# Per-batch output normalisation moved from VectorE to ScalarE, with three rotating output banks

A Trainium2 kernel in raw Bass, reviewed for correctness before it was run.

## The reference

~~~python
import numpy as np
import jax
import jax.numpy as jnp
def _softmax(x, axis=-1):
    return jax.nn.softmax(x, axis=axis)
def _gelu(x):
    return jax.nn.gelu(x, approximate=True)
def _silu(x):
    return jax.nn.silu(x)
def _sigmoid(x):
    return jax.nn.sigmoid(x)
def _layernorm(x, axis=-1, eps=1e-05):
    m = jnp.mean(x, axis=axis, keepdims=True)
    v = jnp.var(x, axis=axis, keepdims=True)
    return (x - m) / jnp.sqrt(v + eps)
def _scatter_add(tgt, idx, src, axis=0):
    return tgt.at[idx].add(src)
def _segment_sum(src, seg, n):
    return jax.ops.segment_sum(src, seg, n)
kernel_name = 'mk_conv_seq_d1_conv_nhwc256_r4_55cb96'
def setup_inputs(seed: int=0):
    np.random.seed(seed)
    _w = jnp.asarray
    def _rec_inputs():
        import jax
        import jax.numpy as jnp
        _gk = jax.random.key(seed)
        x = 7.22e-05 + 1 * jax.random.normal(jax.random.fold_in(_gk, 1), (8, 16, 16, 64), jnp.float32)
        return x
    x = _rec_inputs()
    def _L0_conv_setup():
        import jax, jax.numpy as jnp
        import numpy as np
        def _l2n(v, eps=1e-12):
            return v / (jnp.linalg.norm(v) + eps)
        def _sn(W, u):
            v = _l2n(W.T @ u)
            u_new = _l2n(W @ v)
            v = jax.lax.stop_gradient(v)
            u_new = jax.lax.stop_gradient(u_new)
            sigma = u_new @ (W @ v)
            return W / sigma
        def _conv1x1(x, W, b, u):
            return jnp.einsum('bhwc,cd->bhwd', x, _sn(W, u)) + b
        key = jax.random.key(seed)
        ks = jax.random.split(key, 14)
        B, H, W, C = (8, 16, 16, 64)
        Cq = C // 8
        s = lambda fan_in: 1.0 / np.sqrt(fan_in)
        return {'x': jax.random.normal(ks[0], (B, H, W, C), jnp.float32), 'Wf': jax.random.normal(ks[1], (C, Cq), jnp.float32) * s(C), 'bf': jnp.zeros((Cq,), jnp.float32), 'uf': jax.random.normal(ks[2], (C,), jnp.float32), 'Wg': jax.random.normal(ks[3], (C, Cq), jnp.float32) * s(C), 'bg': jnp.zeros((Cq,), jnp.float32), 'ug': jax.random.normal(ks[4], (C,), jnp.float32), 'Wh': jax.random.normal(ks[5], (C, C), jnp.float32) * s(C), 'bh': jnp.zeros((C,), jnp.float32), 'uh': jax.random.normal(ks[6], (C,), jnp.float32), 'Wc': jax.random.normal(ks[7], (C, C), jnp.float32) * s(C), 'bc': jnp.zeros((C,), jnp.float32), 'uc': jax.random.normal(ks[8], (C,), jnp.float32), 'gamma': jnp.float32(0.7)}
    _L0_conv_all = _L0_conv_setup()
    _L0_conv_in = {k: v for k, v in _L0_conv_all.items() if k in ('Wf', 'bf', 'uf', 'Wg', 'bg', 'ug', 'Wh', 'bh', 'uh', 'Wc', 'bc', 'uc', 'gamma')}
    del _L0_conv_all
    return {'x': x, 'L0_conv_Wf': _L0_conv_in['Wf'], 'L0_conv_bf': _L0_conv_in['bf'], 'L0_conv_uf': _L0_conv_in['uf'], 'L0_conv_Wg': _L0_conv_in['Wg'], 'L0_conv_bg': _L0_conv_in['bg'], 'L0_conv_ug': _L0_conv_in['ug'], 'L0_conv_Wh': _L0_conv_in['Wh'], 'L0_conv_bh': _L0_conv_in['bh'], 'L0_conv_uh': _L0_conv_in['uh'], 'L0_conv_Wc': _L0_conv_in['Wc'], 'L0_conv_bc': _L0_conv_in['bc'], 'L0_conv_uc': _L0_conv_in['uc'], 'L0_conv_gamma': _L0_conv_in['gamma']}
def reference(x, L0_conv_Wf, L0_conv_bf, L0_conv_uf, L0_conv_Wg, L0_conv_bg, L0_conv_ug, L0_conv_Wh, L0_conv_bh, L0_conv_uh, L0_conv_Wc, L0_conv_bc, L0_conv_uc, L0_conv_gamma):
    import jax
    import jax.numpy as jnp
    def _L0_conv_ref(x, Wf, bf, uf, Wg, bg, ug, Wh, bh, uh, Wc, bc, uc, gamma):
        import jax, jax.numpy as jnp
        import numpy as np
        def _l2n(v, eps=1e-12):
            return v / (jnp.linalg.norm(v) + eps)
        def _sn(W, u):
            v = _l2n(W.T @ u)
            u_new = _l2n(W @ v)
            v = jax.lax.stop_gradient(v)
            u_new = jax.lax.stop_gradient(u_new)
            sigma = u_new @ (W @ v)
            return W / sigma
        def _conv1x1(x, W, b, u):
            return jnp.einsum('bhwc,cd->bhwd', x, _sn(W, u)) + b
        B, H, W, C = x.shape
        N = H * W
        flat = lambda t: t.reshape(B, N, t.shape[-1])
        f = flat(_conv1x1(x, Wf, bf, uf))
        g = flat(_conv1x1(x, Wg, bg, ug))
        h = flat(_conv1x1(x, Wh, bh, uh))
        s = jnp.einsum('bqd,bkd->bqk', g, f)
        beta = jax.nn.softmax(s, axis=-1)
        o = jnp.einsum('bqk,bkc->bqc', beta, h)
        o = o.reshape(B, H, W, C)
        o = _conv1x1(o, Wc, bc, uc)
        return gamma * o + x
    def _gn(v, G=32, eps=1e-05):
        B_, H_, W_, C_ = v.shape
        g = v.reshape(B_, H_, W_, G, C_ // G)
        m = jnp.mean(g, axis=(1, 2, 4), keepdims=True)
        s = jnp.var(g, axis=(1, 2, 4), keepdims=True)
        return ((g - m) / jnp.sqrt(s + eps)).reshape(v.shape)
    def _ln_c(v, eps=1e-06):
        m = jnp.mean(v, axis=-1, keepdims=True)
        s = jnp.var(v, axis=-1, keepdims=True)
        return (v - m) / jnp.sqrt(s + eps)
    def _ln_t(v, eps=1e-05):
        m = jnp.mean(v, axis=-1, keepdims=True)
        s = jnp.var(v, axis=-1, keepdims=True)
        return (v - m) / jnp.sqrt(s + eps)
    def _to_tokens(v):
        B_, H_, W_, C_ = v.shape
        return v.reshape(B_, H_ * W_, C_)
    def _from_tokens(t, like):
        return t.reshape(like.shape)
    x = _L0_conv_ref(x, L0_conv_Wf, L0_conv_bf, L0_conv_uf, L0_conv_Wg, L0_conv_bg, L0_conv_ug, L0_conv_Wh, L0_conv_bh, L0_conv_uh, L0_conv_Wc, L0_conv_bc, L0_conv_uc, L0_conv_gamma)
    return x
_drawn_inputs = setup_inputs
def setup_inputs(seed=0):
    import zlib
    import numpy as np
    out = dict(_drawn_inputs(seed))
    spreads = {'L0_conv_bf': (0.0, 0.8),
     'L0_conv_bg': (0.0, 0.369),
     'L0_conv_bh': (0.0, 0.1),
     'L0_conv_bc': (0.0, 0.1)}
    factors = {'L0_conv_uh': 3.383, 'L0_conv_uc': 3.322}
    for name, (base, spread) in spreads.items():
        noise = np.random.default_rng([zlib.crc32(name.encode()), seed]).standard_normal(out[name].shape)
        drawn = base * np.exp(spread * noise) if base else spread * noise
        out[name] = jnp.asarray(drawn.astype(out[name].dtype))
    for name, factor in factors.items():
        out[name] = (out[name] * factor).astype(out[name].dtype)
    return out
~~~

## The kernel before

This version passed the check below.

~~~python
from contextlib import ExitStack
import numpy as np
import concourse.bass as bass
from concourse import mybir
P = 128
B, N, C, D = 8, 256, 64, 8
CHUNKS = 2
SETS = B // CHUNKS
PAIRS = SETS // 2
J = N // P
ROWS = P // SETS
BLOCKS = ROWS // D
V1 = C + 1
EPS = 1e-12
F32 = mybir.dt.float32
F32R = mybir.dt.float32r
ALU = mybir.AluOpType
ACT = mybir.ActivationFunctionType
AX_X = mybir.AxisListType.X
COLS = {}
_at = 0
for _name, _n in (("w_fg", D), ("w_hc", C), ("u_fg", 1), ("u_hc", 1), ("norm_rhs", 8), ("half", 2), ("b_h", 1),
                  ("w_g", 2 * ROWS), ("w_f", 2 * ROWS), ("bias_g", 1), ("bias_f", 1), ("neg_level_g", 1),
                  ("neg_level_f", 1), ("gamma", 1), ("w_hT", P), ("b_c", C)):
    COLS[_name] = (_at, _at + _n)
    _at += _n
NCONST = _at
NORM_CONST = COLS["w_g"][0]
def attention(nc, xt, x, consts, out):
    x_tok = x.rearrange("(s c) (p j) f -> c p s (j f)", c=CHUNKS, j=J)
    out_tok = out.rearrange("(s c) (p j) f -> c p s (j f)", c=CHUNKS, j=J)
    with ExitStack() as ctx:
        def sb(name, shape, dt=F32):
            return ctx.enter_context(nc.sbuf_tensor(name, shape, dt))
        def bank(name):
            return ctx.enter_context(nc.psum_tensor(name, [P, 512], F32))
        def sem(name):
            return ctx.enter_context(nc.semaphore(name))
        cst = sb("cst", [P, NCONST])
        x_t = sb("x_t", [P, CHUNKS, PAIRS, N])
        x_sb = sb("x_sb", [P, CHUNKS, SETS, J, C])
        y = sb("y", [P, 2])
        junk = sb("junk", [P, D + C])
        twice_norm = sb("twice_norm", [P, 2, 4])
        root = sb("root", [P, 8])
        recip_root = sb("recip_root", [P, 8])
        newton = sb("newton", [P, 8])
        r_y = sb("r_y", [P, 2, 2])
        r_w = sb("r_w", [P, 2, 2])
        r_w1 = sb("r_w1", [P, 2, 2])
        inv_sigma = sb("inv_sigma", [P, 2, 2])
        inv_hc = sb("inv_hc", [P, 1])
        v_scale = sb("v_scale", [P, 1])
        bh_wc_row = sb("bh_wc_row", [P, C])
        bias_row = sb("bias_row", [P, C])
        bias_out = sb("bias_out", [P, C])
        w_v = sb("w_v", [P, 2, C])
        gf = sb("gf", [P, CHUNKS, 2, N])
        gf_hi = sb("gf_hi", [P, CHUNKS, 2, N], F32R)
        g_op = sb("g_op", [P, CHUNKS, N], F32R)
        f_lv = sb("f_lv", [P, CHUNKS, N], F32R)
        ident = sb("ident", [P, P])
        neg_ones = sb("neg_ones", [P, P], F32R)
        v_sb = sb("v_sb", [P, CHUNKS, PAIRS, J, 2, V1])
        row_max = sb("row_max", [P, B, J])
        max_diag = sb("max_diag", [P, 2, J, P], F32R)
        p_t = sb("p_t", [P, 3, J, N])
        r_sum = sb("r_sum", [P, B, J])
        o_sb = sb("o_sb", [P, B, J, C])
        one = nc.const_aps.tensor(1.0, [P, 1], mybir.dt.bfloat16)
        table_out = sb("table_out", [P, 2])
        ps_norm = bank("ps_norm")
        ps_gf = [bank("ps_gf0"), bank("ps_gf1")]
        ps_s = [bank("ps_s0"), bank("ps_s1")]
        ps_st = [bank("ps_st0"), bank("ps_st1")]
        ps_v = bank("ps_v")
        def const(name, lo=0, hi=P):
            a, b = COLS[name]
            return cst[lo:hi, a:b]
        norm_consts_in = sem("norm_consts_in")
        consts_in = sem("consts_in")
        xt_in = [sem("xt_in0"), sem("xt_in1")]
        x_in = [sem("x_in0"), sem("x_in1")]
        zeros_set = sem("zeros_set")
        ident_zero = sem("ident_zero")
        ident_set = sem("ident_set")
        ones_set = sem("ones_set")
        t_ready = sem("t_ready")
        y_ready = sem("y_ready")
        norm_rhs_ready = sem("norm_rhs_ready")
        norms_ready = sem("norms_ready")
        roots_ready = sem("roots_ready")
        sigma_step = sem("sigma_step")
        sigma_ready = sem("sigma_ready")
        v_scale_ready = sem("v_scale_ready")
        bias_step = sem("bias_step")
        bias_ready = sem("bias_ready")
        x_bias_ready = sem("x_bias_ready")
        wv_ready = sem("wv_ready")
        bh_wc_ready = sem("bh_wc_ready")
        bh_wc_scaled = sem("bh_wc_scaled")
        wv_copied = sem("wv_copied")
        gf_ready = sem("gf_ready")
        g_copied = [sem(f"g_copied{c}") for c in range(CHUNKS)]
        f_copied = [sem(f"f_copied{c}") for c in range(CHUNKS)]
        g_hi_ready = [sem(f"g_hi_ready{c}") for c in range(CHUNKS)]
        f_hi_ready = [sem(f"f_hi_ready{c}") for c in range(CHUNKS)]
        g_ready = [sem(f"g_ready{c}") for c in range(CHUNKS)]
        f_level_ready = [sem(f"f_level_ready{c}") for c in range(CHUNKS)]
        v_ready = sem("v_ready")
        v_copied = sem("v_copied")
        scores_ready = sem("scores_ready")
        max_ready = sem("max_ready")
        diag_ready = sem("diag_ready")
        scores_t_ready = sem("scores_t_ready")
        probs_ready = sem("probs_ready")
        out_ready = sem("out_ready")
        recip_ready = sem("recip_ready")
        scaled = sem("scaled")
        summed = sem("summed")
        last_done = sem("last_done")
        stored = sem("stored")
        block = ctx.enter_context(nc.Block())
        def set_rows(s):
            return slice(ROWS * s, ROWS * s + ROWS)
        def values(ps):
            return ps[:, :].rearrange("p (a j e f) -> p a j e f", a=PAIRS, j=J, e=2)
        norm_rhs = const("norm_rhs").rearrange("p (n a) -> p n a", n=2)
        squares = ps_norm[:, 256:264]
        bh_wc = ps_st[1][:, 0:C]
        def outputs(k):
            return ps_gf[k % 2][:, 0:2 * J * V1].rearrange("p (b j f) -> p b j f", b=2, j=J)
        def output(i, j):
            if i == B - 1:
                return [ps_norm, ps_v][j][:, 0:V1]
            return outputs(i // 2)[:, i % 2, j]
        @block.sync
        def _(sp):
            sp.dma_start(cst[:, 0:NORM_CONST], consts[:, 0:NORM_CONST]).then_inc(norm_consts_in, 16)
            sp.dma_start(cst[:, NORM_CONST:], consts[:, NORM_CONST:]).then_inc(consts_in, 16)
            sp.dma_start(x_t[:, 1], xt[:, 1]).then_inc(xt_in[1], 16)
            for c in range(CHUNKS):
                sp.dma_start(x_sb[:, c].rearrange("p s j f -> p s (j f)"), x_tok[c]).then_inc(x_in[c], 16)
            for k in range(B // 2 - 1):
                c, s = divmod(2 * k, SETS)
                sp.wait_ge(summed, k + 1)
                sp.dma_start(out_tok[c][:, s:s + 2],
                             o_sb[:, 2 * k:2 * k + 2].rearrange("p b j f -> p b (j f)")).then_inc(stored, 16)
            for i in (B - 2, B - 1):
                sp.wait_ge(last_done, J * (i - (B - 2)) + J)
                sp.dma_start(out_tok[i // SETS][:, i % SETS],
                             o_sb[:, i].rearrange("p j f -> p (j f)")).then_inc(stored, 16)
            sp.wait_ge(stored, 16 * (B // 2 + 1))
        @block.gpsimd
        def _(pool):
            pool.memset(ident[:, :], 0.0).then_inc(ident_zero, 1)
            pool.wait_ge(ident_zero, 1)
            pool.affine_select(out=ident[:, :], in_=ident[:, :], compare_op=ALU.not_equal, fill=1.0, base=0,
                               pattern=[[-1, P]], channel_multiplier=1).then_inc(ident_set, 1)
            pool.memset(v_sb[:, :, :, :, :, C:V1], 1.0).then_inc(ones_set, 1)
            pool.wait_ge(consts_in, 16)
            pool.wait_ge(sigma_ready, 1)
            pool.tensor_tensor(inv_hc[:, :], inv_sigma[:, 1, 0:1], inv_sigma[:, 1, 1:2], ALU.mult).then_inc(bias_step, 1)
            pool.wait_ge(bias_step, 1)
            pool.tensor_tensor(v_scale[:, :], inv_hc[:, :], const("gamma"), ALU.mult).then_inc(v_scale_ready, 1)
            pool.wait_ge(bh_wc_scaled, 1)
            pool.tensor_tensor(bias_row[:, :], bh_wc_row[:, :], const("b_c"), ALU.add).then_inc(bias_step, 1)
            pool.wait_ge(bias_step, 2)
            pool.tensor_scalar(bias_out[:, :], bias_row[:, :], const("gamma"), None, ALU.mult).then_inc(bias_ready, 1)
            pool.wait_ge(bias_ready, 1)
            for c in range(CHUNKS):
                pool.wait_ge(x_in[c], 16)
                xs = x_sb[:, c].rearrange("p s j f -> p (s j) f")
                pool.tensor_tensor(xs, xs, bias_out[:, :].unsqueeze(1).to_broadcast([P, SETS * J, C]),
                                   ALU.add).then_inc(x_bias_ready, 1)
            for k in range(B // 2 - 1):
                c, s = divmod(2 * k, SETS)
                pool.wait_ge(scaled, k + 1)
                pool.wait_ge(x_bias_ready, c + 1)
                pool.tensor_tensor(o_sb[:, 2 * k:2 * k + 2], o_sb[:, 2 * k:2 * k + 2], x_sb[:, c, s:s + 2],
                                   ALU.add).then_inc(summed, 1)
        @block.scalar
        def _(act):
            act.dma_start(x_t[:, 0], xt[:, 0]).then_inc(xt_in[0], 16)
            act.activation(table_out[:, 0:1], one, ACT.Sqrt)
            act.wait_ge(norms_ready, 1)
            act.activation(root[:, :], squares, ACT.Sqrt).then_inc(roots_ready, 1)
            act.activation(table_out[:, 1:2], one, ACT.Exp)
            act.wait_ge(wv_ready, 1)
            act.wait_ge(zeros_set, 1)
            for e in range(2):
                act.activation(w_v[C * e:C * e + C, e, :], ps_v[C * e:C * e + C, 0:C], ACT.Copy).then_inc(wv_copied, 1)
            act.wait_ge(sigma_ready, 1)
            def project(c, name, n, w):
                act.wait_ge(gf_ready, c + 1)
                act.activation(gf[:, c, n], ps_gf[c][:, N * n:N * n + N], ACT.Identity, bias=const(name),
                               scale=inv_sigma[:, 0, w:w + 1]).then_inc([g_copied, f_copied][n][c], 1)
            def first_part(c, n):
                act.wait_ge([g_copied, f_copied][n][c], 1)
                act.activation(gf_hi[:, c, n], gf[:, c, n], ACT.Copy).then_inc([g_hi_ready, f_hi_ready][n][c], 1)
            def copy_values(c):
                act.wait_ge(v_ready, c + 1)
                act.wait_ge(v_scale_ready, 1)
                act.activation(v_sb[:, c, :, :, :, 0:C], values([ps_v, ps_norm][c]), ACT.Copy,
                               scale=v_scale[:, 0:1]).then_inc(v_copied, 1)
            project(0, "bias_g", 0, 1)
            act.wait_ge(bh_wc_ready, 1)
            act.activation(bh_wc_row[:, :], bh_wc, ACT.Copy, scale=inv_sigma[:, 1, 1:2]).then_inc(bh_wc_scaled, 1)
            first_part(0, 0)
            project(1, "bias_f", 1, 0)
            first_part(1, 1)
            project(1, "bias_g", 0, 1)
            first_part(1, 0)
            copy_values(0)
            for i in range(B):
                act.wait_ge(scores_t_ready, i + 1)
                if i >= 3:
                    act.wait_ge(out_ready, J * (i - 2))
                act.activation(p_t[:, i % 3].rearrange("p j n -> p (j n)"), ps_st[i % 2][:, :],
                               ACT.Exp).then_inc(probs_ready, 1)
                if i == 1:
                    copy_values(1)
        @block.vector
        def _(dve):
            dve.memset(w_v[:, :, :], 0.0).then_inc(zeros_set, 1)
            dve.memset(neg_ones[:, :].bitcast(F32), -1.0).then_inc(zeros_set, 1)
            dve.wait_ge(t_ready, 1)
            dve.wait_ge(norm_consts_in, 16)
            for n, (name, lo, w) in enumerate((("w_fg", 0, D), ("w_hc", D, C))):
                dve.tensor_tensor_reduce(junk[:, lo:lo + w], ps_norm[:, lo:lo + w], const(name), 1.0, 0.0, ALU.mult,
                                         ALU.add, y[:, n:n + 1]).then_inc(y_ready, 1)
            dve.wait_ge(y_ready, 2)
            dve.tensor_tensor(norm_rhs[:, :, 0:2], const("half").unsqueeze(1).to_broadcast([P, 2, 2]),
                              y[:, :].unsqueeze(2).to_broadcast([P, 2, 2]), ALU.mult).then_inc(norm_rhs_ready, 1)
            dve.wait_ge(roots_ready, 1)
            dve.reciprocal(recip_root[:, :], root[:, :]).then_inc(sigma_step, 1)
            dve.wait_ge(sigma_step, 1)
            dve.tensor_tensor(newton[:, :], squares, recip_root[:, :], ALU.mult).then_inc(sigma_step, 1)
            dve.wait_ge(sigma_step, 2)
            dve.tensor_tensor(twice_norm[:, :, :].rearrange("p n a -> p (n a)"), newton[:, :], root[:, :],
                              ALU.add).then_inc(sigma_step, 1)
            dve.wait_ge(sigma_step, 3)
            dve.reciprocal(r_y[:, :, :], twice_norm[:, :, 0:2]).then_inc(sigma_step, 1)
            dve.wait_ge(sigma_step, 4)
            dve.scalar_tensor_tensor(out=r_w[:, :, :], in0=twice_norm[:, :, 2:4], scalar=2 * EPS, in1=r_y[:, :, :],
                                     op0=ALU.add, op1=ALU.mult).then_inc(sigma_step, 1)
            dve.wait_ge(sigma_step, 5)
            dve.tensor_scalar(r_w1[:, :, :], r_w[:, :, :], EPS, 1.0, ALU.mult, ALU.add).then_inc(sigma_step, 1)
            dve.wait_ge(sigma_step, 6)
            dve.tensor_tensor(inv_sigma[:, :, :], r_w1[:, :, :], r_w[:, :, :], ALU.mult).then_inc(sigma_ready, 1)
            dve.wait_ge(sigma_ready, 1)
            def split_f(c):
                dve.wait_ge(f_hi_ready[c], 1)
                dve.scalar_tensor_tensor(out=f_lv[:, c], in0=gf_hi[:, c, 1].bitcast(F32), scalar=const("neg_level_f"),
                                         in1=gf[:, c, 1], op0=ALU.mult, op1=ALU.add).then_inc(f_level_ready[c], 1)
            def split_g(c):
                dve.wait_ge(g_hi_ready[c], 1)
                dve.scalar_tensor_tensor(out=g_op[:, c], in0=gf_hi[:, c, 0].bitcast(F32), scalar=const("neg_level_g"),
                                         in1=gf[:, c, 0], op0=ALU.mult, op1=ALU.add).then_inc(g_ready[c], 1)
            dve.wait_ge(gf_ready, 1)
            dve.wait_ge(consts_in, 16)
            dve.tensor_scalar(gf[:, 0, 1], ps_st[0][:, 0:N], inv_sigma[:, 0, 0:1], const("bias_f"), ALU.mult,
                              ALU.add).then_inc(f_copied[0], 1)
            dve.wait_ge(f_copied[0], 1)
            dve.tensor_copy(gf_hi[:, 0, 1], gf[:, 0, 1]).then_inc(f_hi_ready[0], 1)
            split_f(0)
            split_g(0)
            def maxima(i):
                dve.wait_ge(scores_ready, i + 1)
                dve.tensor_reduce(row_max[:, i], ps_s[i % 2][:, :].rearrange("p (j n) -> p j n", j=J), AX_X,
                                  ALU.max).then_inc(max_ready, 1)
            def diagonal(i):
                dve.wait_ge(max_ready, i + 1)
                if i >= 2:
                    dve.wait_ge(scores_t_ready, i - 1)
                dve.tensor_tensor(max_diag[:, i % 2], ident[:, :].unsqueeze(1).to_broadcast([P, J, P]),
                                  row_max[:, i].unsqueeze(2).to_broadcast([P, J, P]), ALU.mult).then_inc(diag_ready, 1)
            def finish(k):
                dve.wait_ge(out_ready, J * (2 * k + 2))
                dve.reciprocal(r_sum[:, 2 * k:2 * k + 2], outputs(k)[:, :, :, C]).then_inc(recip_ready, 1)
                dve.wait_ge(recip_ready, k + 1)
                dve.tensor_tensor(o_sb[:, 2 * k:2 * k + 2], outputs(k)[:, :, :, 0:C],
                                  r_sum[:, 2 * k:2 * k + 2].unsqueeze(3).to_broadcast([P, 2, J, C]),
                                  ALU.mult).then_inc(scaled, 1)
            dve.wait_ge(ident_set, 1)
            maxima(0)
            for i in range(B):
                diagonal(i)
                if i == 0:
                    split_f(1)
                if i == 1:
                    split_g(1)
                if i + 1 < B:
                    maxima(i + 1)
                if i % 2 == 1 and i >= 3:
                    finish(i // 2 - 1)
            dve.wait_ge(x_bias_ready, CHUNKS)
            for i in (B - 2, B - 1):
                for j in range(J):
                    dve.wait_ge(out_ready, J * i + (J if i < B - 1 else j + 1))
                    dve.reciprocal(r_sum[:, i, j:j + 1], output(i, j)[:, C:V1]).then_inc(recip_ready, 1)
                    dve.wait_ge(recip_ready, B // 2 - 1 + J * (i - (B - 2)) + j + 1)
                    dve.scalar_tensor_tensor(out=o_sb[:, i, j], in0=output(i, j)[:, 0:C],
                                             scalar=r_sum[:, i, j:j + 1], in1=x_sb[:, i // SETS, i % SETS, j],
                                             op0=ALU.mult, op1=ALU.add).then_inc(last_done, 1)
        @block.tensor
        def _(pe):
            mm = nc.tensor.matmul
            for _ in range(WARM):
                mm(ps_s[0][:, 0:256], one.to_broadcast([P, P]), one.to_broadcast([P, 256]),
                   start=True, stop=True)
            pe.wait_ge(norm_consts_in, 16)
            for lo in (0, C):
                rows = (lo, lo + C)
                for u, w, col, n in (("u_fg", "w_fg", 0, D), ("u_hc", "w_hc", D, C)):
                    last = mm(ps_norm[lo:lo + C, col:col + n], const(u, *rows).to_broadcast([C, C]), const(w, *rows),
                              start=True, stop=True)
            last.then_inc(t_ready, 1)
            def project(c):
                pe.wait_ge(xt_in[c], 16)
                for n, w in enumerate(("w_g", "w_f")):
                    for a in range(PAIRS):
                        ps = ps_st[0][:, 0:N] if (c, n) == (0, 1) else ps_gf[c][:, N * n:N * n + N]
                        last = mm(ps[2 * ROWS * a:2 * ROWS * (a + 1)], const(w), x_t[:, c, a],
                                  start=True, stop=True)
                last.then_inc(gf_ready, 1)
            def values_of(c):
                if c == 0:
                    pe.wait_ge(wv_copied, 2)
                else:
                    pe.wait_ge(sigma_step, 2)
                ps = values([ps_v, ps_norm][c])
                for a in range(PAIRS):
                    for j in range(J):
                        last = mm(ps[:, a, j].rearrange("p e f -> p (e f)"), x_t[:, c, a, P * j:P * j + P],
                                  w_v[:, :, :].rearrange("p e f -> p (e f)"), start=True, stop=True)
                last.then_inc(v_ready, 1)
            def scores(i):
                c, s = divmod(i, SETS)
                pe.wait_ge(g_ready[c], 1)
                pe.wait_ge(f_level_ready[c], 1)
                if i >= 2:
                    pe.wait_ge(max_ready, i - 1)
                for j in range(J):
                    last = mm(ps_s[i % 2][:, N * j:N * j + N], g_op[set_rows(s), c, P * j:P * j + P], f_lv[set_rows(s), c],
                              start=True, stop=True)
                last.then_inc(scores_ready, 1)
            def scores_t_bank(i):
                return ps_st[i % 2][:, :].rearrange("p (k n) -> p k n", k=J)
            def scores_t(i):
                c, s = divmod(i, SETS)
                if i >= 2:
                    pe.wait_ge(probs_ready, i - 1)
                ps = scores_t_bank(i)
                for k in range(J):
                    mm(ps[:, k], f_lv[set_rows(s), c, P * k:P * k + P], g_op[set_rows(s), c], start=(k == 0), stop=False,
                       skip_group_check=True)
            def subtract_maxima(i):
                pe.wait_ge(diag_ready, i + 1)
                for j in range(J):
                    last = mm(scores_t_bank(i)[:, :, P * j:P * j + P], neg_ones[:, :],
                              max_diag[:, i % 2, j].unsqueeze(1).to_broadcast([P, J, P]), start=False,
                              stop=(j == J - 1), skip_group_check=True)
                last.then_inc(scores_t_ready, 1)
            def attend(i):
                c, s = divmod(i, SETS)
                a, e = divmod(s, 2)
                pe.wait_ge(probs_ready, i + 1)
                pe.wait_ge(v_copied, c + 1)
                if i % 2 == 0:
                    if i >= 4:
                        pe.wait_ge(scaled, i // 2 - 1)
                    else:
                        pe.wait_ge(g_copied[i // 2], 1)
                        pe.wait_ge(f_copied[i // 2], 1)
                if i == 0:
                    pe.wait_ge(ones_set, 1)
                for j in range(J):
                    for k in range(J):
                        for h in range(2):
                            at = P * j + C * h
                            last = mm(output(i, j)[C * h:C * h + C], p_t[:, i % 3, k, at:at + C],
                                      v_sb[:, c, a, k, e], start=(k == 0), stop=(k == J - 1))
                    last.then_inc(out_ready, 1)
            pe.wait_ge(norm_rhs_ready, 1)
            for n in range(2):
                last = mm(squares[:, 4 * n:4 * n + 4], y[:, n:n + 1].to_broadcast([P, P]), norm_rhs[:, n],
                          start=True, stop=True)
            last.then_inc(norms_ready, 1)
            pe.wait_ge(consts_in, 16)
            project(0)
            mm(ps_v[:, 0:C], const("w_hT", C, P), const("w_hc", C, P), start=True, stop=True).then_inc(wv_ready, 1)
            mm(bh_wc, const("b_h", C, P).to_broadcast([C, P]), const("w_hc", C, P), start=True,
               stop=True).then_inc(bh_wc_ready, 1)
            project(1)
            values_of(0)
            pe.wait_ge(zeros_set, 2)
            scores(0)
            scores(1)
            scores_t(0)
            values_of(1)
            scores(2)
            pe.wait_ge(bh_wc_scaled, 1)
            for i in range(B):
                subtract_maxima(i)
                if i >= 1:
                    attend(i - 1)
                if i + 1 < B:
                    scores_t(i + 1)
                if i + 3 < B:
                    scores(i + 3)
            attend(B - 1)
WARM = 15
def pack_constants(Wf, bf, uf, Wg, bg, ug, Wh, bh, uh, Wc, bc, uc, gamma):
    z = np.zeros((P, NCONST), np.float32)
    def col(name):
        return z[:, COLS[name][0]:COLS[name][1]]
    col("w_fg")[:C], col("w_fg")[C:] = Wf, Wg
    col("w_hc")[:C], col("w_hc")[C:] = Wh, Wc
    col("u_fg")[:, 0] = np.concatenate([uf, ug])
    col("u_hc")[:, 0] = np.concatenate([uh, uc])
    for n, u in enumerate((uf, ug, uh, uc)):
        col("norm_rhs")[C * (n % 2):C * (n % 2) + C, 4 * (n // 2) + 2 + n % 2] = u
    col("half")[:C, 0] = 1.0
    col("half")[C:, 1] = 1.0
    col("bias_g")[:, 0] = np.tile(bg, P // D)
    col("bias_f")[:, 0] = np.tile(bf, P // D)
    part = np.arange(P) // D % BLOCKS
    col("neg_level_g")[:, 0] = np.where(part // 2 == 1, -1.0, 0.0)
    col("neg_level_f")[:, 0] = np.where(part % 2 == 1, -1.0, 0.0)
    col("gamma")[:] = gamma
    col("b_h")[C:, 0] = bh
    for e in range(2):
        rows, cols = slice(C * e, C * e + C), slice(ROWS * e, ROWS * e + ROWS)
        col("w_g")[rows, cols] = np.tile(Wg, (1, BLOCKS))
        col("w_f")[rows, cols] = np.tile(Wf, (1, BLOCKS))
        col("w_hT")[C:, C * e:C * e + C] = Wh.T
    col("b_c")[:] = bc
    return z
def kernel(**inputs):
    import numpy as _np
    import concourse.bacc as _bacc
    from concourse.bass_utils import run_bass_kernel_spmd as _run
    a = {k.replace("L0_conv_", ""): _np.asarray(v) for k, v in inputs.items()}
    x = a.pop("x")
    shape = x.shape
    xt = x.reshape(PAIRS, 2, CHUNKS, P, J, C).transpose(1, 5, 2, 0, 4, 3).reshape(P, CHUNKS, PAIRS, N)
    arrays = {"in_xt": _np.ascontiguousarray(xt), "in_x": _np.ascontiguousarray(x.reshape(B, N, C)),
              "in_consts": pack_constants(**a)}
    nc = _bacc.Bacc("TRN2", target_bir_lowering=False, num_devices=1)
    args = [nc.dram_tensor(k, v.shape, F32, kind="ExternalInput").ap() for k, v in arrays.items()]
    out = nc.dram_tensor("out", (B, N, C), F32, kind="ExternalOutput").ap()
    attention(nc, *args, out)
    r = _run(nc, [arrays], core_ids=[0])
    return r.results[0]["out"].reshape(shape)
~~~

## The change

The change normalises the attention output one batch at a time instead of in pairs. VectorE only inverts the softmax sums (`invert_sums`), and ScalarE multiplies by them in `scale(i)` as it copies each batch out of PSUM. The outputs rotate over three banks, `OUT_BANKS = (ps_gf[0], ps_gf[1], ps_v)`. The last two batches keep the fused scale-and-add on VectorE to shorten the tail.

~~~diff
--- before.py
+++ after.py
@@ -73,8 +73,9 @@
         ps_gf = [bank("ps_gf0"), bank("ps_gf1")]
         ps_s = [bank("ps_s0"), bank("ps_s1")]
         ps_st = [bank("ps_st0"), bank("ps_st1")]
         ps_v = bank("ps_v")
+        OUT_BANKS = (ps_gf[0], ps_gf[1], ps_v)
         def const(name, lo=0, hi=P):
             a, b = COLS[name]
             return cst[lo:hi, a:b]
         norm_consts_in = sem("norm_consts_in")
@@ -127,14 +128,14 @@
             return ps[:, :].rearrange("p (a j e f) -> p a j e f", a=PAIRS, j=J, e=2)
         norm_rhs = const("norm_rhs").rearrange("p (n a) -> p n a", n=2)
         squares = ps_norm[:, 256:264]
         bh_wc = ps_st[1][:, 0:C]
-        def outputs(k):
-            return ps_gf[k % 2][:, 0:2 * J * V1].rearrange("p (b j f) -> p b j f", b=2, j=J)
         def output(i, j):
-            if i == B - 1:
-                return [ps_norm, ps_v][j][:, 0:V1]
-            return outputs(i // 2)[:, i % 2, j]
+            if (i, j) == (B - 1, 0):
+                return ps_norm[:, 0:V1]
+            return OUT_BANKS[i % len(OUT_BANKS)][:, V1 * j:V1 * j + V1]
+        def out_sums(i):
+            return OUT_BANKS[i % len(OUT_BANKS)][:, 0:J * V1].rearrange("p (j f) -> p j f", j=J)[:, :, C]
         @block.sync
         def _(sp):
             sp.dma_start(cst[:, 0:NORM_CONST], consts[:, 0:NORM_CONST]).then_inc(norm_consts_in, 16)
             sp.dma_start(cst[:, NORM_CONST:], consts[:, NORM_CONST:]).then_inc(consts_in, 16)
@@ -174,9 +175,9 @@
                 pool.tensor_tensor(xs, xs, bias_out[:, :].unsqueeze(1).to_broadcast([P, SETS * J, C]),
                                    ALU.add).then_inc(x_bias_ready, 1)
             for k in range(B // 2 - 1):
                 c, s = divmod(2 * k, SETS)
-                pool.wait_ge(scaled, k + 1)
+                pool.wait_ge(scaled, 2 * k + 2)
                 pool.wait_ge(x_bias_ready, c + 1)
                 pool.tensor_tensor(o_sb[:, 2 * k:2 * k + 2], o_sb[:, 2 * k:2 * k + 2], x_sb[:, c, s:s + 2],
                                    ALU.add).then_inc(summed, 1)
         @block.scalar
@@ -202,8 +203,13 @@
                 act.wait_ge(v_ready, c + 1)
                 act.wait_ge(v_scale_ready, 1)
                 act.activation(v_sb[:, c, :, :, :, 0:C], values([ps_v, ps_norm][c]), ACT.Copy,
                                scale=v_scale[:, 0:1]).then_inc(v_copied, 1)
+            def scale(i):
+                act.wait_ge(recip_ready, i + 1)
+                for j in range(J):
+                    last = act.activation(o_sb[:, i, j], output(i, j)[:, 0:C], ACT.Copy, scale=r_sum[:, i, j:j + 1])
+                last.then_inc(scaled, 1)
             project(0, "bias_g", 0, 1)
             act.wait_ge(bh_wc_ready, 1)
             act.activation(bh_wc_row[:, :], bh_wc, ACT.Copy, scale=inv_sigma[:, 1, 1:2]).then_inc(bh_wc_scaled, 1)
             first_part(0, 0)
@@ -219,8 +225,10 @@
                 act.activation(p_t[:, i % 3].rearrange("p j n -> p (j n)"), ps_st[i % 2][:, :],
                                ACT.Exp).then_inc(probs_ready, 1)
                 if i == 1:
                     copy_values(1)
+                if i >= 2:
+                    scale(i - 2)
         @block.vector
         def _(dve):
             dve.memset(w_v[:, :, :], 0.0).then_inc(zeros_set, 1)
             dve.memset(neg_ones[:, :].bitcast(F32), -1.0).then_inc(zeros_set, 1)
@@ -274,8 +282,29 @@
                 if i >= 2:
                     dve.wait_ge(scores_t_ready, i - 1)
                 dve.tensor_tensor(max_diag[:, i % 2], ident[:, :].unsqueeze(1).to_broadcast([P, J, P]),
                                   row_max[:, i].unsqueeze(2).to_broadcast([P, J, P]), ALU.mult).then_inc(diag_ready, 1)
+            def invert_sums(i):
+                dve.wait_ge(out_ready, J * (i + 1))
+                dve.reciprocal(r_sum[:, i], out_sums(i)).then_inc(recip_ready, 1)
+            dve.wait_ge(gf_ready, 1)
+            dve.wait_ge(consts_in, 16)
+            dve.tensor_scalar(gf[:, 0, 1], ps_st[0][:, 0:N], inv_sigma[:, 0, 0:1], const("bias_f"), ALU.mult,
+                              ALU.add).then_inc(f_copied[0], 1)
+            dve.wait_ge(f_copied[0], 1)
+            dve.tensor_copy(gf_hi[:, 0, 1], gf[:, 0, 1]).then_inc(f_hi_ready[0], 1)
+            split_f(0)
+            split_g(0)
+            def maxima(i):
+                dve.wait_ge(scores_ready, i + 1)
+                dve.tensor_reduce(row_max[:, i], ps_s[i % 2][:, :].rearrange("p (j n) -> p j n", j=J), AX_X,
+                                  ALU.max).then_inc(max_ready, 1)
+            def diagonal(i):
+                dve.wait_ge(max_ready, i + 1)
+                if i >= 2:
+                    dve.wait_ge(scores_t_ready, i - 1)
+                dve.tensor_tensor(max_diag[:, i % 2], ident[:, :].unsqueeze(1).to_broadcast([P, J, P]),
+                                  row_max[:, i].unsqueeze(2).to_broadcast([P, J, P]), ALU.mult).then_inc(diag_ready, 1)
             def finish(k):
                 dve.wait_ge(out_ready, J * (2 * k + 2))
                 dve.reciprocal(r_sum[:, 2 * k:2 * k + 2], outputs(k)[:, :, :, C]).then_inc(recip_ready, 1)
                 dve.wait_ge(recip_ready, k + 1)
@@ -291,19 +320,24 @@
                 if i == 1:
                     split_g(1)
                 if i + 1 < B:
                     maxima(i + 1)
-                if i % 2 == 1 and i >= 3:
-                    finish(i // 2 - 1)
+                if i >= 2:
+                    invert_sums(i - 2)
             dve.wait_ge(x_bias_ready, CHUNKS)
-            for i in (B - 2, B - 1):
-                for j in range(J):
-                    dve.wait_ge(out_ready, J * i + (J if i < B - 1 else j + 1))
-                    dve.reciprocal(r_sum[:, i, j:j + 1], output(i, j)[:, C:V1]).then_inc(recip_ready, 1)
-                    dve.wait_ge(recip_ready, B // 2 - 1 + J * (i - (B - 2)) + j + 1)
-                    dve.scalar_tensor_tensor(out=o_sb[:, i, j], in0=output(i, j)[:, 0:C],
-                                             scalar=r_sum[:, i, j:j + 1], in1=x_sb[:, i // SETS, i % SETS, j],
-                                             op0=ALU.mult, op1=ALU.add).then_inc(last_done, 1)
+            invert_sums(B - 2)
+            dve.wait_ge(recip_ready, B - 1)
+            def scale_and_add(i, j):
+                dve.scalar_tensor_tensor(out=o_sb[:, i, j], in0=output(i, j)[:, 0:C], scalar=r_sum[:, i, j:j + 1],
+                                         in1=x_sb[:, i // SETS, i % SETS, j], op0=ALU.mult,
+                                         op1=ALU.add).then_inc(last_done, 1)
+            for j in range(J):
+                scale_and_add(B - 2, j)
+            for j in range(J):
+                dve.wait_ge(out_ready, J * (B - 1) + j + 1)
+                dve.reciprocal(r_sum[:, B - 1, j:j + 1], output(B - 1, j)[:, C:V1]).then_inc(recip_ready, 1)
+                dve.wait_ge(recip_ready, B + j)
+                scale_and_add(B - 1, j)
         @block.tensor
         def _(pe):
             mm = nc.tensor.matmul
             for _ in range(WARM):
@@ -366,14 +400,13 @@
                 c, s = divmod(i, SETS)
                 a, e = divmod(s, 2)
                 pe.wait_ge(probs_ready, i + 1)
                 pe.wait_ge(v_copied, c + 1)
-                if i % 2 == 0:
-                    if i >= 4:
-                        pe.wait_ge(scaled, i // 2 - 1)
-                    else:
-                        pe.wait_ge(g_copied[i // 2], 1)
-                        pe.wait_ge(f_copied[i // 2], 1)
+                if i < 2:
+                    pe.wait_ge(g_copied[i], 1)
+                    pe.wait_ge(f_copied[i], 1)
+                if i >= len(OUT_BANKS):
+                    pe.wait_ge(scaled, i - len(OUT_BANKS) + 1)
                 if i == 0:
                     pe.wait_ge(ones_set, 1)
                 for j in range(J):
                     for k in range(J):
~~~

## The check

The check is the build for the chip, then a run in the instruction-level simulator with its race detector on. The run must end, and the outputs must be finite and agree with the reference within bounds. The ways it can end:

A. it passes
B. a data race: two accesses to the same memory (SBUF, PSUM or DRAM) that nothing orders, a PSUM bank conflict among them
C. a semaphore race: a wait that different increments can meet, or an increment or clear that is not ordered with a wait and can change what the wait sees
D. deadlock or hang: instructions wait on each other for ever, whether the build finds the cycle, the simulator stops, or the run times out
E. NaN or inf turns up in an output or on the way
F. wrong values: finite, but they differ from the reference by more than the check allows
G. a read of memory that was never written or still holds another tile's data, or an access out of bounds
H. the build refuses the kernel: no space, an operand or instruction that the hardware rules do not allow, or a check of the builder such as low-precision accumulation
I. the chip stops the program with an error

## The review, before the run

**VectorE program order (highest risk).** The hunk after `diagonal` adds `invert_sums`. It then adds a second copy of code that is still present above it: the `tensor_scalar` into `gf[:, 0, 1]`, the `tensor_copy` into `gf_hi[:, 0, 1]`, `split_f(0)`, `split_g(0)`, and the definitions of `maxima` and `diagonal`. No line of the diff removes the first copy. The definitions are harmless, but the instructions are emitted twice.

Semaphore values: the first copy takes `f_copied[0]`, `f_hi_ready[0]`, `f_level_ready[0]` and `g_ready[0]` to 1. The second copy takes each to 2. Every wait on them still asks for 1.

- `scores(0)` waits `pe.wait_ge(g_ready[c], 1)` and `pe.wait_ge(f_level_ready[c], 1)`, which the first copy meets. TensorE then reads `g_op[:, 0]` and `f_lv[:, 0]`. The second `split_f(0)` and `split_g(0)` rewrite both tensors, and nothing holds them behind those reads.
- The second `tensor_scalar` reads `ps_st[0][:, 0:N]`. Its waits, `gf_ready` 1 and `consts_in` 16, were met long before. `scores_t(0)` writes the same PSUM bank. For i < 2 it has no wait of its own and follows only `scores(0)` and `scores(1)`, which the first copy released. The read and the write are unordered, on one bank and the same quadrants.
- Inside the second copy, `dve.wait_ge(f_copied[0], 1)` is already true. The `tensor_copy` therefore reads `gf[:, 0, 1]` without waiting for the second `tensor_scalar`. `split_f(0)` likewise reads `gf_hi` behind a stale `f_hi_ready[0]`. The Trainium skill's VectorE page says program order alone does not make a same-engine read-after-write safe.

The rewritten values would mostly equal the old ones, so the numbers could survive. A detector that judges ordering does not depend on that.

**Dead code.** `finish` still names the deleted `outputs`, but nothing calls it, so no NameError arises.

**Output banks: safe.**
- Batches 0, 3, 6 use `ps_gf[0]`; 1, 4 and (7, j=1) use `ps_gf[1]`; 2, 5 use `ps_v`; (7, j=0) uses `ps_norm`.
- For i >= 3, `pe.wait_ge(scaled, i - len(OUT_BANKS) + 1)` covers batch i−3. For i = 7 it asks 5, so `scale(4)` is done.
- First use of the `ps_gf` banks waits `g_copied[i]` and `f_copied[i]`.
- First use of `ps_v` at i = 2 comes after `v_copied` 1. `ps_norm` at i = 7 comes after `v_copied` 2.

**Counts: safe.**
- `recip_ready` gets 7 from `invert_sums(0..6)`, then 8 and 9. The waits are i+1, B−1 = 7, and B+j = 8, 9.
- `scaled` gets 6, from `scale(0..5)`. Pool asks 2, 4, 6 through `2 * k + 2`, and TensorE asks at most 5.
- `out_ready` is 2 per batch, matching `J * (i + 1)`.
- `last_done` is 4, and SP asks 2 and 4.

**Progress: safe.** At trip i, ScalarE needs `recip_ready` i−1. VectorE supplies it after `attend(i-2)`, which TensorE issues in its trip i−1. That attend needs only `scale(i-5)`. No cycle forms, and the extra increments only raise counts.

**o_sb and r_sum: safe.** VectorE writes `r_sum` before `recip_ready`. ScalarE writes `o_sb` and raises `scaled` on its second activation, and Pool adds in place after that. The last two batches are written into `o_sb` only on VectorE.

**Shapes and numerics: safe.** `out_sums(i)` is [P, J] and matches `r_sum[:, i]`. Each output is 65 columns, two per bank. The Copy activation with a [P, 1] scale was already in use for `v_sb`.

**Semaphore race.** Each doubled semaphore is raised by VectorE alone, in program order. The passing version already had waits below a counter's final value, such as `gf_ready` 1 of 2, so this should be reported as a data race.

Least trust: the repeated chunk-0 f/g preparation between `invert_sums` and the second `maxima`.

Chances: A 3%, B 89%, C 3%, D 1%, E 0.5%, F 1.5%, G 0.5%, H 1%, I 0.5%.

Forecast: B

## The result

The version failed with a data race.

~~~text
RaceCondition: Single-core race (core 0)
WRITE(gf) without proper synchronization with prior op READ(gf) which is DVE instruction #17, but this WRITE is only synchronized with DVE instructions through #16.
Prior Instruction I-201 : DVE TensorScalarPtr wait:S[f_hi_ready0]>=1 out=[dt.float32r@f_lv_set:[[512, 128], [1, 256]]] in=[dt.float32@gf_hi_set+256:[[1024, 128], [1, 256]], dt.float32@cst_set+216:[[410, 128], [1, 1]], dt.float32@gf_set+256:[[1024, 128], [1, 256]]] op0=AluOpType.mult reverse0=False op1=AluOpType.add reverse1=False apply_transpose=False is_tensor_scalar_addr=False is_scalar_tensor_tensor=True is_tensor_tensor_scan=False negate_second_output=False  update:S[f_level_ready0]++1
Current Instruction I-206 : DVE TensorScalarPtr wait:S[consts_in]>=16 out=[dt.float32@gf_set+256:[[1024, 128], [1, 256]]] in=[dt.float32@ps_st0_set:[[512, 128], [1, 256]], dt.float32@inv_sigma_set:[[4, 128], [1, 1]], dt.float32@cst_set+214:[[410, 128], [1, 1]]] op0=AluOpType.mult reverse0=False op1=AluOpType.add reverse1=False apply_transpose=False is_tensor_scalar_addr=False is_scalar_tensor_tensor=False is_tensor_tensor_scan=False negate_second_output=False  update:S[f_copied0]++1
~~~

## The repair

A later version passed the same check. Against the failing version:

~~~diff
--- before.py
+++ after.py
@@ -286,31 +286,6 @@
             def invert_sums(i):
                 dve.wait_ge(out_ready, J * (i + 1))
                 dve.reciprocal(r_sum[:, i], out_sums(i)).then_inc(recip_ready, 1)
-            dve.wait_ge(gf_ready, 1)
-            dve.wait_ge(consts_in, 16)
-            dve.tensor_scalar(gf[:, 0, 1], ps_st[0][:, 0:N], inv_sigma[:, 0, 0:1], const("bias_f"), ALU.mult,
-                              ALU.add).then_inc(f_copied[0], 1)
-            dve.wait_ge(f_copied[0], 1)
-            dve.tensor_copy(gf_hi[:, 0, 1], gf[:, 0, 1]).then_inc(f_hi_ready[0], 1)
-            split_f(0)
-            split_g(0)
-            def maxima(i):
-                dve.wait_ge(scores_ready, i + 1)
-                dve.tensor_reduce(row_max[:, i], ps_s[i % 2][:, :].rearrange("p (j n) -> p j n", j=J), AX_X,
-                                  ALU.max).then_inc(max_ready, 1)
-            def diagonal(i):
-                dve.wait_ge(max_ready, i + 1)
-                if i >= 2:
-                    dve.wait_ge(scores_t_ready, i - 1)
-                dve.tensor_tensor(max_diag[:, i % 2], ident[:, :].unsqueeze(1).to_broadcast([P, J, P]),
-                                  row_max[:, i].unsqueeze(2).to_broadcast([P, J, P]), ALU.mult).then_inc(diag_ready, 1)
-            def finish(k):
-                dve.wait_ge(out_ready, J * (2 * k + 2))
-                dve.reciprocal(r_sum[:, 2 * k:2 * k + 2], outputs(k)[:, :, :, C]).then_inc(recip_ready, 1)
-                dve.wait_ge(recip_ready, k + 1)
-                dve.tensor_tensor(o_sb[:, 2 * k:2 * k + 2], outputs(k)[:, :, :, 0:C],
-                                  r_sum[:, 2 * k:2 * k + 2].unsqueeze(3).to_broadcast([P, 2, J, C]),
-                                  ALU.mult).then_inc(scaled, 1)
             dve.wait_ge(ident_set, 1)
             maxima(0)
             for i in range(B):
~~~

## Why

The change pasted a second copy of the chunk-0 preparation into the VectorE block, after `invert_sums`. The first copy was left above it. Among the pasted lines are these, of which the first three lead to the write in the message:

- `dve.wait_ge(gf_ready, 1)`
- `dve.wait_ge(consts_in, 16)`
- the `dve.tensor_scalar(gf[:, 0, 1], ps_st[0][:, 0:N], ...` statement
- `split_f(0)`
- `split_g(0)`

The `tensor_copy` into `gf_hi[:, 0, 1]` is repeated as well.

The two instructions in the message can be placed from their operands. I-201 writes `f_lv` at offset 0 and reads `gf_set+256`. With `gf` shaped [P, CHUNKS, 2, N] and N = 256, that offset is `gf[:, 0, 1]`, so I-201 is a `split_f(0)`. I-206 writes the same `gf_set+256` from `ps_st0_set`, so it is the `tensor_scalar`. In either copy the `tensor_scalar` precedes `split_f(0)`. A `tensor_scalar` that follows a `split_f(0)` must therefore be the second one, and I-201 is the first `split_f(0)`.

VectorE's order of events is then:

1. The first `tensor_scalar` writes `gf[:, 0, 1]` and raises `f_copied[0]`.
2. The `tensor_copy` waits on that and raises `f_hi_ready[0]`.
3. `split_f(0)` waits for `f_hi_ready[0]`, reads `gf_hi` and `gf[:, 0, 1]`, and raises `f_level_ready[0]`.
4. `split_g(0)` waits for `g_hi_ready[0]`, which ScalarE raises.
5. The second `tensor_scalar` waits for `gf_ready` and `consts_in`, then writes `gf[:, 0, 1]`.

Step 3 itself raises only `f_level_ready[0]`, and VectorE never waits on that semaphore. The waits between step 3 and the write of step 5 are on semaphores raised by TensorE, ScalarE and a DMA, and none of those increments is ordered behind `split_f(0)`. The last wait that shows VectorE one of its own instructions finished is the one at step 3, on the `tensor_copy`. This fits the message: the read is #17, and the write is synchronized only through #16. The detector requires a wait or an explicit drain between a VectorE read and a later VectorE overwrite, even though both are on one engine.

In the version before, nothing rewrote `gf[:, 0, 1]` after `split_f(0)`, so no such wait was needed.

The repair deletes the pasted block and the uncalled `finish` left over from the version before, and nothing else. The block's instruction-emitting lines, from `dve.wait_ge(gf_ready, 1)` to `split_g(0)`, are the cure: the second write to `gf` no longer exists. This is not silencing the check, because no wait was bent to satisfy it. The deleted second definitions of `maxima` and `diagonal` emit nothing and repeat the earlier ones. `finish`, which still names the removed `outputs`, was never called. Those deletions have nothing to do with the race.

The redesign itself, with `OUT_BANKS`, `scale`, `invert_sums` and the new counts for `scaled` and `recip_ready`, is untouched by the repair and passed with it.

The run stopped at its first report. It does not settle whether the detector would also have reported other unordered pairs that the second copy creates. Two such pairs are its writes of `f_lv` and `g_op` against the reads of `scores(0)`, and its read of `ps_st[0]` against the writes of `scores_t(0)`. It also does not settle whether the semaphores raised twice would have drawn a complaint. The numerical outcome was not run.

## On a chip

For the reported pair nothing shown proves harm: both instructions are on VectorE in program order, and the stale accesses the Trainium skill's VectorE page measures are reads after writes, not a write after a read. The same paste also leaves a VectorE read of `ps_st[0]` unordered with TensorE's writes in `scores_t(0)`. If those two overlapped, the Trainium skill's PSUM page says the chip raises a collision error and the reads can return wrong data (not run).

## The review in hindsight

The review was right on the letter and on the cause. The deciding step was noticing that "No line of the diff removes the first copy. The definitions are harmless, but the instructions are emitted twice." It then listed accesses of the repeated instructions and waits that were already met.

One real gap is that the pair the detector reported is not in its list. The review examined the second copy against TensorE, and the second copy's own reads after writes. It did not set the second copy's first write, to `gf[:, 0, 1]`, against the first copy's last reader of that buffer, `split_f(0)`. Walking VectorE's stream in order would have met this pair first: `split_f(0)` raises only `f_level_ready[0]`, and VectorE never waits on it.

Its clearing of the output banks and semaphore counts was borne out, since the repair left them unchanged and passed.

## What to carry to other kernels

When a change moves or inserts code in a manually synchronised engine block, check whether any emitting statement now stands twice, and read the added lines against the unchanged ones above them. A repeated statement inherits waits that its first copy may already have passed, so check what orders each of its writes behind the earlier readers and writers of that buffer, including those on the same engine, and each of its reads behind the repeated write it depends on. Look first at the earliest repeated write and the last instruction that read its target.
